# A change to a kernel

A Trainium2 kernel in Tile for eight cores. Each change is traced through the code before it is run; then its result is given, and at the end why.

## The inputs

From the reference program:

~~~python
kernel_name = 'mk_adaln_d1_jaxref_r8_4649f5'
~~~

The reference program's inputs, by name, type and shape, before any split over the cores:

~~~text
L0_attn_x: bfloat16 [4, 512, 256]
L0_attn_attn_norm_w: bfloat16 [256]
L0_attn_ffn_norm_w: bfloat16 [256]
L0_attn_w_qkv: bfloat16 [768, 256]
L0_attn_w_o: bfloat16 [256, 256]
L0_attn_w_up: bfloat16 [1024, 256]
L0_attn_w_down: bfloat16 [256, 512]
L0_ffn_Wg: bfloat16 [704, 256]
L0_ffn_Wu: bfloat16 [704, 256]
L0_ffn_Wd: bfloat16 [256, 704]
L0_ffn_Wr: bfloat16 [8, 256]
L0_ffn_Ag: bfloat16 [8, 16, 256]
L0_ffn_Bg: bfloat16 [8, 704, 16]
L0_ffn_Au: bfloat16 [8, 16, 256]
L0_ffn_Bu: bfloat16 [8, 704, 16]
L0_ffn_Ad: bfloat16 [8, 16, 704]
L0_ffn_Bd: bfloat16 [8, 256, 16]
L0_c: bfloat16 [4, 256]
L0_wmod: bfloat16 [256, 1536]
~~~

## The kernel

This version passes the check below. Lines that stand in the diff are not repeated here, as marked.

~~~python
import ml_dtypes
import numpy as np
from concourse import mybir
from concourse.bass import MemoryType
BF = mybir.dt.bfloat16
F32 = mybir.dt.float32
F16 = mybir.dt.float16
ALU = mybir.AluOpType
ACT = mybir.ActivationFunctionType
AX = mybir.AxisListType
NEG = -1.0e30
EPS = 1e-5
def input_shard_spec():
    return {
        "L0_attn_x": (("core_a", "core_b"), "hbm", None),
        "L0_c": (("core_a", "core_b"), None),
    }
def _consts():
    p = np.arange(128)
    ident = np.eye(128)
    p32 = np.arange(32)
    tri = np.where(p32[None, :] > (p % 32)[:, None], NEG, 0.0)
    i32 = (p32[None, :] == (p % 32)[:, None]) * 1.0
    ones = np.ones((128, 128))
    lm = [np.where(p[None, :] > (p % 32)[:, None] + 32 * ch, NEG, 0.0) for ch in range(4)]
    half = (p // 4) % 2
    inv = 1.0 / 10000.0 ** ((p % 4) * 2 / 8.0)
    ang = inv[:, None] * p[None, :]
    cos = np.cos(ang)
    sin = np.sin(ang) * np.where(half == 1, 1.0, -1.0)[:, None]
    pm = ((p[:, None] // 8) % 4 == np.arange(4)[None, :]).astype(np.float64)
    iota = np.tile(np.repeat(np.arange(8.0), 16), (128, 1))
    bfc = np.concatenate([ident, tri, i32, ones] + lm, 1).astype(ml_dtypes.bfloat16)
    f32c = np.concatenate([cos, sin, pm, iota], 1).astype(np.float32)
    return bfc, f32c
def kernel(tc, ins, outs):
    nc = tc.nc
    V, S, G, T = nc.vector, nc.scalar, nc.gpsimd, nc.tensor
    out = outs[0]
    bfc, f32c = _consts()
    cb_d = nc.inline_tensor(bfc, name="cbf")
    cf_d = nc.inline_tensor(f32c, name="cf32")
    with (
        tc.sbuf_pool(name="w", bufs=1) as W,
        tc.sbuf_pool(name="a", bufs=1) as A,
        tc.sbuf_pool(name="r", bufs=3) as R,
        tc.psum_pool(name="ps", bufs=2) as P,
        nc.allow_non_contiguous_dma(reason="small loads"),
    ):
        def wt(name, shape, dt=BF):
# ... lines 51 to 208 stand in the diff
        rotT = at("rotT", [128, 2, 512])
        for kc in range(2):
            a = qkvT[:, kc, 0:512].rearrange("p (h s d) -> p h s d", s=2, d=4)
# ... lines 212 to 220 stand in the diff
            t1 = R.tile([128, 2, 128], F32, name="t1")
# ... lines 222 to 300 stand in the diff
            rc = R.tile([128, 32, 1], F32, name="rc")
# ... lines 302 to 380 stand in the diff
            S.activation(t8[:], d8[:], ACT.Tanh, scale=0.5)
            u8 = R.tile([128, 8], F32, name="u8")
            V.tensor_scalar(u8[:], t8[:], -1.0, 1.0, ALU.mult, ALU.add)
            V.reciprocal(u8[:], u8[:])
            e8 = R.tile([128, 8], F32, name="e8")
            V.scalar_tensor_tensor(e8[:], t8[:], 1.0, u8[:], ALU.add, ALU.mult)
            sm = R.tile([128, 1], F32, name="sm")
            V.tensor_reduce(sm[:], e8[:], AX.X, ALU.add)
            V.reciprocal(sm[:], sm[:])
# ... lines 390 to 452 stand in the diff
            cc.wait_inc(recv, 16, acquire=[every[:]])
        nc.sync.dma_start(out=out[:, :, :].rearrange("b (h k p) d -> p (b h) k d", h=2, k=2), in_=every[:].rearrange("p r (k d) -> p r k d", k=2))
~~~

## The check

Each version is built for the chip and then run in the instruction-level simulator with its race detector on. The run must end, and the outputs must be finite and agree with the reference within bounds. A version can fail by a data race, a semaphore race, a deadlock, NaN or inf, wrong values, a read of memory that it has not written, or a refusal by the build. The simulator fills memory that was never written with NaN and refuses most reads of bytes that still belong to an earlier tile. Tile gives a tile its slot at its first write; tiles of one tag take their slots in the order in which the code first writes them, while other ready work may be reordered; a deadlock over slots is found when the kernel is built.

## Change 1, to the kernel above

~~~diff
--- before.py
+++ after.py
@@ -51,158 +51,111 @@
             return W.tile(shape, dt, name=name)
         def at(name, shape, dt=BF):
             return A.tile(shape, dt, name=name)
+        def bank(dt=F32):
+            return P.tile([128, 512 if dt == F32 else 1024], dt, name="mm", bufs=4)
+        def bank2():
+            return P.tile([128, 2, 512], F32, name="s", bufs=2)
+        D = nc.sync.dma_start
+        cT = wt("cT", [128, 2])
+        D(out=cT[:], in_=ins["L0_c"][:, :].rearrange("o (k p) -> p (o k)", p=128))
         x_sb = wt("x_sb", [128, 2, 256])
-        nc.sync.dma_start(out=x_sb[:], in_=ins["L0_attn_x"][:, :, :].rearrange("o (b p) d -> p (o b) d", p=128))
+        nc.scalar.dma_start(out=x_sb[:], in_=ins["L0_attn_x"][:, :, :].rearrange("o (b p) d -> p (o b) d", p=128))
+        wmod = wt("wmod", [128, 2, 1536])
+        wsrc = ins["L0_wmod"][:, :].rearrange("(k p) n -> p k n", p=128)
+        D(out=wmod[:, :, 0:512], in_=wsrc[:, :, 0:512])
         cbf = wt("cbf", [128, 832])
-        nc.scalar.dma_start(out=cbf[:], in_=cb_d[:, :])
-        cT = wt("cT", [128, 2])
-        nc.gpsimd.dma_start(out=cT[:], in_=ins["L0_c"][:, :].rearrange("o (k p) -> p (o k)", p=128))
+        D(out=cbf[:, 0:128], in_=cb_d[:, 0:128])
         nw = wt("nw", [128, 4])
-        nc.gpsimd.dma_start(out=nw[:, 0:2], in_=ins["L0_attn_attn_norm_w"][:].rearrange("(k p) -> p k", p=128))
-        nc.gpsimd.dma_start(out=nw[:, 2:4], in_=ins["L0_attn_ffn_norm_w"][:].rearrange("(k p) -> p k", p=128))
-        wmod = wt("wmod", [128, 2, 1536])
-        nc.sync.dma_start(out=wmod[:], in_=ins["L0_wmod"][:, :].rearrange("(k p) n -> p k n", p=128))
-        cf = wt("cf", [128, 388], F32)
-        nc.scalar.dma_start(out=cf[:], in_=cf_d[:, :])
+        D(out=nw[:, 0:2], in_=ins["L0_attn_attn_norm_w"][:].rearrange("(k p) -> p k", p=128))
+        D(out=nw[:, 2:4], in_=ins["L0_attn_ffn_norm_w"][:].rearrange("(k p) -> p k", p=128))
         def load(name, key, shape, pat, **kw):
             t = wt(name, shape)
-            nc.sync.dma_start(out=t[:], in_=ins[key][:, :].rearrange(pat, **kw))
+            D(out=t[:], in_=ins[key][:, :].rearrange(pat, **kw))
             return t
         qkv_n = load("qkv_n", "L0_attn_w_qkv", [128, 6, 256], "(c p) h -> p c h", p=128)
+        cf = wt("cf", [128, 388], F32)
+        D(out=cf[:], in_=cf_d[:, :])
+        D(out=cbf[:, 128:832], in_=cb_d[:, 128:832])
+        D(out=wmod[:, :, 512:1536], in_=wsrc[:, :, 512:1536])
         wo_n = load("wo_n", "L0_attn_w_o", [128, 2, 256], "(c p) h -> p c h", p=128)
         up_n = load("up_n", "L0_attn_w_up", [128, 8, 256], "(c p) h -> p c h", p=128)
         dn_n = load("dn_n", "L0_attn_w_down", [128, 2, 512], "(c p) h -> p c h", p=128)
-        def load704(name, key, eng):
+        wr_n = wt("wr_n", [8, 256])
+        D(out=wr_n[:], in_=ins["L0_ffn_Wr"][:, :])
+        ag_n = wt("ag_n", [128, 256])
+        D(out=ag_n[:], in_=ins["L0_ffn_Ag"][:, :, :].rearrange("e r d -> (e r) d"))
+        au_n = wt("au_n", [128, 256])
+        D(out=au_n[:], in_=ins["L0_ffn_Au"][:, :, :].rearrange("e r d -> (e r) d"))
+        def load704(name, key):
             t = wt(name, [128, 6, 256])
-            eng.dma_start(out=t[:, 0:5, :], in_=ins[key][0:640, :].rearrange("(c p) h -> p c h", p=128))
-            eng.dma_start(out=t[0:64, 5, :], in_=ins[key][640:704, :])
+            D(out=t[:, 0:5, :], in_=ins[key][0:640, :].rearrange("(c p) h -> p c h", p=128))
+            D(out=t[0:64, 5, :], in_=ins[key][640:704, :])
             return t
-        wg_n = load704("wg_n", "L0_ffn_Wg", nc.sync)
-        wu_n = load704("wu_n", "L0_ffn_Wu", nc.sync)
-        wd_n = load("wd_n", "L0_ffn_Wd", [128, 2, 704], "(c p) h -> p c h", p=128)
-        ag_n = wt("ag_n", [128, 256])
-        nc.sync.dma_start(out=ag_n[:], in_=ins["L0_ffn_Ag"][:, :, :].rearrange("e r d -> (e r) d"))
-        au_n = wt("au_n", [128, 256])
-        nc.sync.dma_start(out=au_n[:], in_=ins["L0_ffn_Au"][:, :, :].rearrange("e r d -> (e r) d"))
-        wr_n = wt("wr_n", [8, 256])
-        nc.sync.dma_start(out=wr_n[:], in_=ins["L0_ffn_Wr"][:, :])
-        ad_n = wt("ad_n", [128, 704])
-        nc.sync.dma_start(out=ad_n[:], in_=ins["L0_ffn_Ad"][:, :, :].rearrange("e r d -> (e r) d"))
+        wg_n = load704("wg_n", "L0_ffn_Wg")
+        wu_n = load704("wu_n", "L0_ffn_Wu")
         def loadB(name, key):
             t = wt(name, [128, 6, 8, 16])
             for c in range(6):
                 n = 128 if c < 5 else 64
-                nc.gpsimd.dma_start(out=t[0:n, c], in_=ins[key][:, c * 128:c * 128 + n, :].rearrange("e f r -> f e r"))
+                D(out=t[0:n, c], in_=ins[key][:, c * 128:c * 128 + n, :].rearrange("e f r -> f e r"))
             return t
         bg_n = loadB("bg_n", "L0_ffn_Bg")
         bu_n = loadB("bu_n", "L0_ffn_Bu")
+        wd_n = load("wd_n", "L0_ffn_Wd", [128, 2, 704], "(c p) h -> p c h", p=128)
+        ad_n = wt("ad_n", [128, 704])
+        D(out=ad_n[:], in_=ins["L0_ffn_Ad"][:, :, :].rearrange("e r d -> (e r) d"))
         bd_n = wt("bd_n", [128, 2, 8, 16])
         for c in range(2):
-            nc.gpsimd.dma_start(out=bd_n[:, c], in_=ins["L0_ffn_Bd"][:, c * 128:c * 128 + 128, :].rearrange("e f r -> f e r"))
-        ident = cbf[:, 0:128]
+            D(out=bd_n[:, c], in_=ins["L0_ffn_Bd"][:, c * 128:c * 128 + 128, :].rearrange("e f r -> f e r"))
+        ident, tri, i32, ones = cbf[:, 0:128], cbf[:, 128:160], cbf[:, 160:192], cbf[:, 192:320]
         cosT, sinT, pm, iota = cf[:, 0:128], cf[:, 128:256], cf[:, 256:260], cf[:, 260:388]
-        idh = wt("idh", [128, 128], F16)
-        V.tensor_copy(idh[:], ident)
-        mhalf = wt("mhalf", [128, 1], F32)
-        G.memset(mhalf[:], -0.5)
-        nwf = wt("nwf", [128, 4], F32)
-        V.tensor_copy(nwf[:], nw[:])
-        flip = [0]
-        def trans(dst, srcs, scale=None, mult=None):
-            n = sum(s.shape[0] for s in srcs)
-            k = srcs[0].shape[1]
-            pt = P.tile([128, 1024], BF, name="tp")
-            o = 0
-            for s in srcs:
-                T.transpose(pt[0:k, o:o + s.shape[0]], s, ident[0:s.shape[0], 0:s.shape[0]])
-                o += s.shape[0]
-            if scale is not None:
-                V.tensor_scalar(dst, pt[0:k, 0:n], scale, None, ALU.mult)
-            elif mult is not None:
-                V.tensor_scalar(dst, pt[0:k, 0:n], mult, None, ALU.mult)
-            else:
-                flip[0] ^= 1
-                if flip[0]:
-                    S.copy(dst, pt[0:k, 0:n])
-                else:
-                    V.tensor_copy(dst, pt[0:k, 0:n])
+        def rstd(dst, var):
+            G.tensor_scalar(dst, var, EPS, -0.5, ALU.add, ALU.pow)
+        def mean_rstd(src, nm):
+            st = R.tile([128, 6], F32, name="st")
+            V.bn_stats(st[:], src)
+            mv = R.tile([128, 2], F32, name="mv" + nm)
+            V.bn_aggr(mv[:], st[:])
+            rs = R.tile([128, 1], F32, name="rs" + nm)
+            rstd(rs[:], mv[:, 1:2])
+            return mv, rs
         th = at("th", [128, 2], F32)
         S.activation(th[:], cT[:], ACT.Tanh, scale=0.5)
         sc = at("sc", [128, 2], F32)
         V.tensor_scalar(sc[:], th[:], 1.0, 0.5, ALU.add, ALU.mult)
         V.tensor_tensor(sc[:], sc[:], cT[:], ALU.mult)
-        shi = at("shi", [128, 2])
+        shi = at("shi", [128, 2], F16)
         V.tensor_copy(shi[:], sc[:])
-        slo = at("slo", [128, 2])
-        V.tensor_tensor(slo[:], sc[:], shi[:], ALU.subtract)
-        shb = at("shb", [128, 4, 128])
+        shb = at("shb", [128, 4, 128], F16)
         for k in range(2):
             V.tensor_copy(shb[:, k], shi[:, k:k + 1].to_broadcast([128, 128]))
-            V.tensor_copy(shb[:, 2 + k], slo[:, k:k + 1].to_broadcast([128, 128]))
-        mod = at("mod", [128, 6, 256], F32)
-        for n in range(3):
-            mp = P.tile([128, 512], F32, name="mm")
-            for i in range(4):
-                T.matmul(mp[:], lhsT=shb[:, i], rhs=wmod[:, i % 2, n * 512:n * 512 + 512], start=i == 0, stop=i == 3)
-            S.copy(mod[:, 2 * n:2 * n + 2].rearrange("p a b -> p (a b)"), mp[:])
-        mc = P.tile([128, 512], F32, name="mm")
-        for j, n in enumerate((3, 4)):
-            for kc in range(2):
-                for i in range(2):
-                    T.matmul(mc[:, 2 * j + kc:2 * j + kc + 1], lhsT=wmod[:, i, n * 256 + kc * 128:n * 256 + kc * 128 + 128],
-                             rhs=shi[:, i:i + 1], start=i == 0, stop=i == 1)
-        modc = at("modc", [128, 4], F32)
-        V.tensor_copy(modc[:, 0:2], mc[:, 0:2])
-        V.tensor_scalar(modc[:, 2:4], mc[:, 2:4], 1.0, None, ALU.add)
-        sa, ga, gb = mod[:, 0], mod[:, 2], mod[:, 5]
+        pmod = bank()
+        for i in range(2):
+            T.matmul(pmod[:], lhsT=shb[:, i], rhs=wmod[:, i, 0:512], start=i == 0, stop=i == 1)
+        stats = [mean_rstd(x_sb[:, b], "a") for b in range(2)]
+        idh = wt("idh", [128, 128], F16)
+        V.tensor_copy(idh[:], ident)
+        nwf = wt("nwf", [128, 4], F32)
+        G.tensor_copy(nwf[:], nw[:])
         ca1 = at("ca1", [128, 256], F32)
-        V.tensor_scalar(ca1[:], mod[:, 1], 1.0, None, ALU.add)
-        gs = {}
-        for nm, g in (("ga", ga), ("gb", gb)):
-            sg = R.tile([128, 256], F32, name="sg")
-            V.tensor_scalar(sg[:], g, 0.0, 2.0, ALU.is_ge, ALU.mult)
-            ab = R.tile([128, 256], F32, name="ab")
-            V.scalar_tensor_tensor(ab[:], g, -1.0, g, ALU.mult, ALU.max)
-            V.tensor_scalar(ab[:], ab[:], 0.25, None, ALU.max)
-            gt = at(nm, [128, 256], F32)
-            V.scalar_tensor_tensor(gt[:], sg[:], 1.0, ab[:], ALU.subtract, ALU.mult)
-            gs[nm] = gt
-        def rstd(dst, var, eps):
-            t = R.tile([128, 1], F32, name="ve")
-            V.tensor_scalar(t[:], var, eps[0], eps[1], ALU.mult, ALU.add)
-            G.tensor_tensor(dst, t[:], mhalf[:], ALU.pow)
-        def lnorm(dst, src, b):
-            st = R.tile([128, 6], F32, name="st")
-            V.bn_stats(st[:], src)
-            mv = R.tile([128, 2], F32, name="mv")
-            V.bn_aggr(mv[:], st[:])
-            rs = R.tile([128, 1], F32, name="rs")
-            rstd(rs[:], mv[:, 1:2], (1.0, EPS))
-            V.tensor_scalar(dst, src, mv[:, 0:1], rs[:], ALU.subtract, ALU.mult)
-        def rms(dst, src):
-            jk = R.tile([128, 256], F32, name="jk")
-            ss = R.tile([128, 1], F32, name="ss")
-            S.activation(jk[:], src, ACT.Square, accum_out=ss[:])
-            rs = R.tile([128, 1], F32, name="rs")
-            rstd(rs[:], ss[:], (1.0 / 256, EPS))
-            V.tensor_scalar(dst, src, rs[:], None, ALU.mult)
-        def totrans(dst, src_b):
-            pt = P.tile([128, 1024], F16, name="tp")
-            for kc in range(2):
-                T.transpose(pt[:, kc * 128:kc * 128 + 128], src_b[:, kc * 128:kc * 128 + 128], idh[:])
-            return pt
-        h = at("h", [128, 2, 256], F32)
-        hT = at("hT", [128, 2, 256], F16)
-        for b in range(2):
-            xn = R.tile([128, 256], F32, name="xn")
-            lnorm(xn[:], x_sb[:, b], b)
-            V.tensor_tensor(xn[:], xn[:], ca1[:], ALU.mult)
-            V.tensor_tensor(h[:, b], xn[:], sa, ALU.add)
-            hn = R.tile([128, 256], F16, name="hn")
-            rms(hn[:], h[:, b])
-            pt = totrans(None, hn)
-            for kc in range(2):
-                V.tensor_scalar(hT[:, kc, b * 128:b * 128 + 128], pt[:, kc * 128:kc * 128 + 128], nwf[:, kc:kc + 1], None, ALU.mult)
+        V.tensor_scalar(ca1[:], pmod[:, 256:512], 1.0, None, ALU.add)
+        flip = [0]
+        def trans(dst, srcs, mult=None, pt=None):
+            n = sum(s.shape[0] for s in srcs)
+            k = srcs[0].shape[1]
+            if pt is None:
+                pt = bank(BF)
+            o = 0
+            for s in srcs:
+                T.transpose(pt[0:k, o:o + s.shape[0]], s, ident[0:s.shape[0], 0:s.shape[0]])
+                o += s.shape[0]
+            flip[0] ^= 1
+            if mult is not None:
+                V.tensor_scalar(dst, pt[0:k, 0:n], mult, None, ALU.mult)
+            elif flip[0]:
+                S.copy(dst, pt[0:k, 0:n])
+            else:
+                V.tensor_copy(dst, pt[0:k, 0:n])
         qkvT = at("qkvT", [128, 2, 768])
         for kc in range(2):
             trans(qkvT[:, kc], [qkv_n[:, c, kc * 128:kc * 128 + 128] for c in range(6)])
@@ -212,9 +165,38 @@
             r = rotT[:, kc].rearrange("p (h s d) -> p h s d", s=2, d=4)
             for s in range(2):
                 G.tensor_copy(r[:, :, s], a[:, :, 1 - s])
+        def rms(dst, src):
+            jk = R.tile([128, 256], F32, name="jk")
+            ss = R.tile([128, 1], F32, name="ss")
+            S.activation(jk[:], src, ACT.Square, scale=1.0 / 16, accum_out=ss[:])
+            rs = R.tile([128, 1], F32, name="rsq")
+            rstd(rs[:], ss[:])
+            V.tensor_scalar(dst, src, rs[:], None, ALU.mult)
+        def to_feature(dst, ts, src, scale, bias=None):
+            pt = bank(F16)
+            for kc in range(2):
+                T.transpose(pt[:, kc * 128:kc * 128 + 128], src[:, kc * 128:kc * 128 + 128], idh[:])
+            if bias is None:
+                V.tensor_scalar(dst[:, 0, ts], pt[:, 0:128], scale[:, 0:1], None, ALU.mult)
+                S.activation(dst[:, 1, ts], pt[:, 128:256], ACT.Copy, scale=scale[:, 1:2])
+            else:
+                V.tensor_scalar(dst[:, 0, ts], pt[:, 0:128], scale[:, 0:1], bias[:, 0:1], ALU.mult, ALU.add)
+                S.activation(dst[:, 1, ts], pt[:, 128:256], ACT.Identity, scale=scale[:, 1:2], bias=bias[:, 1:2])
+        TS = [slice(0, 128), slice(128, 256)]
+        h = at("h", [128, 2, 256], F32)
+        hT = at("hT", [128, 2, 256], F16)
+        for b in range(2):
+            mv, rs = stats[b]
+            xn = R.tile([128, 256], F32, name="xn")
+            V.scalar_tensor_tensor(xn[:], x_sb[:, b], mv[:, 0:1], ca1[:], ALU.subtract, ALU.mult)
+            V.scalar_tensor_tensor(h[:, b], xn[:], rs[:], pmod[:, 0:256], ALU.mult, ALU.add)
+            hn = R.tile([128, 256], F16, name="hn")
+            rms(hn[:], h[:, b])
+            to_feature(hT, TS[b], hn, nwf[:, 0:2])
         qkT = at("qkT", [128, 4, 256], F16)
-        for c in range(4):
-            pa = P.tile([128, 512], F32, name="mm")
+        mqk = at("mqk", [128, 4, 2, 4, 128], F16)
+        for c in (2, 0, 3, 1):
+            pa = bank()
             for w, o in ((qkvT, 0), (rotT, 256)):
                 for kc in range(2):
                     T.matmul(pa[:, o:o + 256], lhsT=w[:, kc, c * 128:c * 128 + 128], rhs=hT[:, kc], start=kc == 0, stop=kc == 1)
@@ -222,79 +204,78 @@
             V.tensor_tensor(t1[:], pa[:, 0:256].rearrange("p (b t) -> p b t", b=2), cosT.unsqueeze(1).to_broadcast([128, 2, 128]), ALU.mult)
             t2 = R.tile([128, 2, 128], F32, name="t2")
             V.tensor_tensor(t2[:], pa[:, 256:512].rearrange("p (b t) -> p b t", b=2), sinT.unsqueeze(1).to_broadcast([128, 2, 128]), ALU.mult)
-            V.tensor_tensor(qkT[:, c], t1[:].rearrange("p b t -> p (b t)"), t2[:].rearrange("p b t -> p (b t)"), ALU.add)
+            E = V if c >= 2 else G
+            E.tensor_tensor(qkT[:, c], t1[:].rearrange("p b t -> p (b t)"), t2[:].rearrange("p b t -> p (b t)"), ALU.add)
+            q3 = qkT[:, c].rearrange("p (b t) -> p b t", b=2)
+            for j in range(4):
+                if c >= 2 and j < 2:
+                    V.tensor_scalar(mqk[:, c, :, j], q3, pm[:, j:j + 1], None, ALU.mult)
+                elif j >= 2:
+                    S.activation(mqk[:, c, :, j], q3, ACT.Copy, scale=pm[:, j:j + 1])
+                else:
+                    G.tensor_scalar(mqk[:, c, :, j], q3, pm[:, j:j + 1], None, ALU.mult)
         v9 = at("v9", [128, 2, 32, 9], F16)
         G.memset(v9[:], 1.0)
         for b in range(2):
-            pv = P.tile([128, 512], F32, name="mm")
-            for kc in range(2):
-                T.matmul(pv[:, 0:256], lhsT=hT[:, kc, b * 128:b * 128 + 128], rhs=qkvT[:, kc, 512:768], start=kc == 0, stop=kc == 1)
+            pv = bank()
+            for kc in range(2):
+                T.matmul(pv[:, 0:256], lhsT=hT[:, kc, TS[b]], rhs=qkvT[:, kc, 512:768], start=kc == 0, stop=kc == 1)
             S.copy(v9[:, b, :, 0:8], pv[:, 0:256].rearrange("p (h d) -> p h d", d=8))
-        mqk = at("mqk", [128, 4, 2, 4, 128], F16)
-        for c in range(4):
-            for j in range(4):
-                V.tensor_scalar(mqk[:, c, :, j], qkT[:, c].rearrange("p (b t) -> p b t", b=2), pm[:, j:j + 1], None, ALU.mult)
-        tri, i32, ones = cbf[:, 128:160], cbf[:, 160:192], cbf[:, 192:320]
+        GR = [slice(32 * g, 32 * g + 32) for g in range(4)]
         nm = at("nm", [128, 2, 2, 4, 4])
         dg = at("dg", [128, 2, 8, 4, 32])
+        def pass1(dst, b, c, ch):
+            n = 32 * ch + 32
+            for ps in GR:
+                T.matmul(dst[ps], lhsT=qkT[ps, c, b * 128 + 32 * ch:b * 128 + 32 * ch + 32], rhs=mqk[ps, 2 + c, b, :, 0:n], start=True, stop=False, skip_group_check=True)
+            d4 = dst.rearrange("p (j k) -> p j k", j=4)
+            for ps in GR:
+                T.matmul(d4[ps, :, n - 32:n], lhsT=ident[ps, ps], rhs=tri[ps].unsqueeze(1).to_broadcast([32, 4, 32]), start=False, stop=True, skip_group_check=True)
+        def rmax(dst, src, k):
+            V.tensor_reduce(dst, src.rearrange("p (j k) -> p j k", k=k), AX.X, ALU.max, negate=True)
+        def maxima(b):
+            for c in range(2):
+                xa = bank2()
+                pass1(xa[:, 0], b, c, 3)
+                rmax(nm[:, b, c, :, 3], xa[:, 0], 128)
+                pass1(xa[:, 1, 0:384], b, c, 2)
+                pass1(xa[:, 1, 384:512], b, c, 0)
+                rmax(nm[:, b, c, :, 2], xa[:, 1, 0:384], 96)
+                rmax(nm[:, b, c, :, 0], xa[:, 1, 384:512], 32)
+            xb = bank()
+            for c in range(2):
+                pass1(xb[:, 256 * c:256 * c + 256], b, c, 1)
+            V.tensor_reduce(nm[:, b, :, :, 1], xb[:].rearrange("p (c j k) -> p c j k", c=2, k=64), AX.X, ALU.max, negate=True)
+            V.tensor_tensor(dg[:, b].rearrange("p a h q -> p (a h) q"), nm[:, b].rearrange("p c j h -> p (c j h)").unsqueeze(2).to_broadcast([128, 32, 32]),
+                            i32.unsqueeze(1).to_broadcast([128, 32, 32]), ALU.mult)
+        pTs = {}
+        def probs(b, c, g2):
+            if b not in pTs:
+                pTs[b] = A.tile([128, 32, 128], F16, name="pT%d" % b)
+            pT = pTs[b]
+            s2 = bank2()
+            for gi in range(2):
+                ps = GR[g2 * 2 + gi]
+                T.matmul(s2[:, gi], lhsT=ones[ps], rhs=dg[ps, b, 4 * c:4 * c + 4].rearrange("p j h q -> p (j h q)"), start=True, stop=False, skip_group_check=True)
+            for ch in range(4):
+                for gi in range(2):
+                    ps = GR[g2 * 2 + gi]
+                    T.matmul(s2[:, gi].rearrange("p (j h q) -> p j h q", j=4, h=4)[:, :, ch], lhsT=cbf[ps, 320 + 128 * ch:448 + 128 * ch],
+                             rhs=i32[ps].unsqueeze(1).to_broadcast([32, 4, 32]), start=False, stop=False, skip_group_check=True)
+            for gi in range(2):
+                ps = GR[g2 * 2 + gi]
+                T.matmul(s2[:, gi], lhsT=qkT[ps, 2 + c, TS[b]], rhs=mqk[ps, c, b], start=False, stop=True, skip_group_check=True)
+            h0 = c * 16 + g2 * 8
+            S.activation(pT[:, h0:h0 + 8].rearrange("p a k -> p (a k)"), s2[:].rearrange("p a k -> p (a k)"), ACT.Exp, scale=8 ** -0.5)
         ctxT = at("ctxT", [128, 2, 256], F16)
         woT = at("woT", [128, 2, 256])
-        for kc in range(2):
-            trans(woT[:, kc], [wo_n[:, c, kc * 128:kc * 128 + 128] for c in range(2)])
         upT = at("upT", [128, 2, 1024])
-        for kc in range(2):
-            trans(upT[:, kc], [up_n[:, c, kc * 128:kc * 128 + 128] for c in range(8)])
         dnT = at("dnT", [128, 4, 256])
-        trans(dnT[:].rearrange("p a b -> p (a b)"), [dn_n[:, o, f * 128:f * 128 + 128] for f in range(4) for o in range(2)])
         x2 = at("x2", [128, 2, 256], F32)
         x2T = at("x2T", [128, 2, 256], F16)
-        GR = [slice(32 * g, 32 * g + 32) for g in range(4)]
-        for b in range(2):
-            def pass1(dst, c, ch):
-                n = 32 * ch + 32
-                for ps in GR:
-                    T.matmul(dst[ps], lhsT=qkT[ps, c, b * 128 + 32 * ch:b * 128 + 32 * ch + 32], rhs=mqk[ps, 2 + c, b, :, 0:n], start=True, stop=False, skip_group_check=True)
-                d4 = dst.rearrange("p (j k) -> p j k", j=4)
-                for ps in GR:
-                    T.matmul(d4[ps, :, n - 32:n], lhsT=ident[ps, ps], rhs=tri[ps].unsqueeze(1).to_broadcast([32, 4, 32]), start=False, stop=True, skip_group_check=True)
-            def rmax(src, ch, k):
-                V.tensor_reduce(nm[:, b, :, :, ch], src.rearrange("p c (j k) -> p c j k", k=k), AX.X, ALU.max, negate=True)
-            x0 = P.tile([128, 2, 512], F32, name="s", bufs=2)
-            for c in range(2):
-                pass1(x0[:, c], c, 3)
-            rmax(x0[:], 3, 128)
-            x1 = P.tile([128, 2, 512], F32, name="s", bufs=2)
-            for c in range(2):
-                pass1(x1[:, c, 0:384], c, 2)
-                pass1(x1[:, c, 384:512], c, 0)
-            rmax(x1[:, :, 0:384], 2, 96)
-            rmax(x1[:, :, 384:512], 0, 32)
-            x2_ = P.tile([128, 2, 512], F32, name="s", bufs=2)
-            for c in range(2):
-                pass1(x2_[:, 0, 256 * c:256 * c + 256], c, 1)
-            rmax(x2_[:, 0].rearrange("p (c n) -> p c n", c=2), 1, 64)
-            V.tensor_tensor(dg[:, b].rearrange("p a h q -> p (a h) q"), nm[:, b].rearrange("p c j h -> p (c j h)").unsqueeze(2).to_broadcast([128, 32, 32]),
-                            i32.unsqueeze(1).to_broadcast([128, 32, 32]), ALU.mult)
-        for b in range(2):
-            ts = slice(b * 128, b * 128 + 128)
-            pT = R.tile([128, 32, 128], F16, name="pT", bufs=2)
-            for c in range(2):
-                for g2 in range(2):
-                    s2 = P.tile([128, 2, 512], F32, name="s", bufs=2)
-                    for gi in range(2):
-                        ps = GR[g2 * 2 + gi]
-                        T.matmul(s2[:, gi], lhsT=ones[ps], rhs=dg[ps, b, 4 * c:4 * c + 4].rearrange("p j h q -> p (j h q)"), start=True, stop=False)
-                    for ch in range(4):
-                        for gi in range(2):
-                            ps = GR[g2 * 2 + gi]
-                            T.matmul(s2[:, gi].rearrange("p (j h q) -> p j h q", j=4, h=4)[:, :, ch], lhsT=cbf[ps, 320 + 128 * ch:448 + 128 * ch],
-                                     rhs=i32[ps].unsqueeze(1).to_broadcast([32, 4, 32]), start=False, stop=False, skip_group_check=True)
-                    for gi in range(2):
-                        ps = GR[g2 * 2 + gi]
-                        T.matmul(s2[:, gi], lhsT=qkT[ps, 2 + c, ts], rhs=mqk[ps, c, b], start=False, stop=True)
-                    h0 = c * 16 + g2 * 8
-                    S.activation(pT[:, h0:h0 + 8].rearrange("p a k -> p (a k)"), s2[:].rearrange("p a k -> p (a k)"), ACT.Exp, scale=8 ** -0.5)
-            cx = P.tile([128, 512], F32, name="mm")
+        def context(b):
+            pT = pTs[b]
+            cx = bank()
             for hh in range(32):
                 T.matmul(cx[:, hh * 9:hh * 9 + 9], lhsT=pT[:, hh], rhs=v9[:, b, hh], start=True, stop=True)
             cx3 = cx[:, 0:288].rearrange("p (h d) -> p h d", d=9)
@@ -302,79 +283,114 @@
             V.reciprocal(rc[:], cx3[:, :, 8:9])
             cn = R.tile([128, 256], F16, name="cn")
             V.tensor_tensor(cn[:].rearrange("p (h d) -> p h d", d=8), cx3[:, :, 0:8], rc[:].to_broadcast([128, 32, 8]), ALU.mult)
-            pt = totrans(None, cn)
-            V.tensor_copy(ctxT[:, :, ts], pt[:, 0:256].rearrange("p (k t) -> p k t", k=2))
-            po = P.tile([128, 512], F32, name="mm")
-            for kc in range(2):
-                T.matmul(po[:, 0:256], lhsT=ctxT[:, kc, ts], rhs=woT[:, kc], start=kc == 0, stop=kc == 1)
+            pt = bank(F16)
+            for kc in range(2):
+                T.transpose(pt[:, kc * 128:kc * 128 + 128], cn[:, kc * 128:kc * 128 + 128], idh[:])
+            V.tensor_copy(ctxT[:, :, TS[b]], pt[:, 0:256].rearrange("p (k t) -> p k t", k=2))
+            po = bank()
+            for kc in range(2):
+                T.matmul(po[:, 0:256], lhsT=ctxT[:, kc, TS[b]], rhs=woT[:, kc], start=kc == 0, stop=kc == 1)
             V.tensor_tensor(x2[:, b], h[:, b], po[:, 0:256], ALU.add)
             hn = R.tile([128, 256], F16, name="hn")
             rms(hn[:], x2[:, b])
-            pt = totrans(None, hn)
-            for kc in range(2):
-                V.tensor_scalar(x2T[:, kc, ts], pt[:, kc * 128:kc * 128 + 128], nwf[:, 2 + kc:3 + kc], None, ALU.mult)
-        gT = at("gT", [128, 2, 704])
-        uT = at("uT", [128, 2, 704])
-        for dst, src in ((gT, wg_n), (uT, wu_n)):
-            for kc in range(2):
-                trans(dst[:, kc], [src[0:(128 if c < 5 else 64), c, kc * 128:kc * 128 + 128] for c in range(6)])
-        arT = at("arT", [128, 2, 264])
+            to_feature(x2T, TS[b], hn, nwf[:, 2:4])
+        maxima(0)
+        probs(0, 0, 0)
+        probs(0, 0, 1)
+        maxima(1)
+        probs(0, 1, 0)
+        probs(0, 1, 1)
         for kc in range(2):
-            ks = slice(kc * 128, kc * 128 + 128)
-            trans(arT[:, kc], [ag_n[:, ks], au_n[:, ks], wr_n[:, ks]])
-        bgT = at("bgT", [128, 704])
-        buT = at("buT", [128, 704])
-        for dst, src in ((bgT, bg_n), (buT, bu_n)):
-            trans(dst[:], [src[0:(128 if c < 5 else 64), c].rearrange("p e r -> p (e r)") for c in range(6)], mult=2.0)
-        wdT = at("wdT", [128, 6, 256])
-        trans(wdT[:, 0:4].rearrange("p a b -> p (a b)"), [wd_n[:, o, f * 128:f * 128 + 128] for f in range(4) for o in range(2)])
-        trans(wdT[:, 4], [wd_n[:, o, 512:640] for o in range(2)])
-        trans(wdT[0:64, 5], [wd_n[:, o, 640:704] for o in range(2)])
-        adT = at("adT", [128, 6, 128])
-        trans(adT[:, 0:5].rearrange("p a b -> p (a b)"), [ad_n[:, f * 128:f * 128 + 128] for f in range(5)])
-        trans(adT[0:64, 5], [ad_n[:, 640:704]])
-        bdT = at("bdT", [128, 256])
-        trans(bdT[:], [bd_n[:, c].rearrange("p e r -> p (e r)") for c in range(2)], mult=2.0)
+            trans(woT[:, kc], [wo_n[:, c, kc * 128:kc * 128 + 128] for c in range(2)])
+        context(0)
+        for c in range(2):
+            for g2 in range(2):
+                probs(1, c, g2)
+        context(1)
+        V.tensor_tensor(sc[:], sc[:], shi[:], ALU.subtract)
+        for k in range(2):
+            V.tensor_copy(shb[:, 2 + k], sc[:, k:k + 1].to_broadcast([128, 128]))
+        gs = []
+        for o in (512, 1280):
+            pg = bank()
+            for i in range(4):
+                T.matmul(pg[:, 0:256], lhsT=shb[:, i], rhs=wmod[:, i % 2, o:o + 256], start=i == 0, stop=i == 3)
+            gr = R.tile([128, 256], F32, name="gr")
+            S.copy(gr[:], pg[:, 0:256])
+            sg = R.tile([128, 256], F32, name="sg")
+            G.tensor_scalar(sg[:], gr[:], 0.0, 2.0, ALU.is_ge, ALU.mult)
+            G.tensor_scalar(sg[:], sg[:], -1.0, None, ALU.add)
+            ab = R.tile([128, 256], F32, name="ab")
+            V.scalar_tensor_tensor(ab[:], gr[:], -1.0, gr[:], ALU.mult, ALU.max)
+            V.tensor_scalar(ab[:], ab[:], 0.25, None, ALU.max)
+            gt = at("gate%d" % o, [128, 256], F32)
+            G.tensor_tensor(gt[:], sg[:], ab[:], ALU.mult)
+            gs.append(gt)
+        ga, gb = gs
+        mc = bank()
+        for j, n in enumerate((3, 4)):
+            for kc in range(2):
+                for i in range(2):
+                    T.matmul(mc[:, 2 * j + kc:2 * j + kc + 1], lhsT=wmod[:, i, n * 256 + kc * 128:n * 256 + kc * 128 + 128],
+                             rhs=shi[:, i:i + 1], start=i == 0, stop=i == 1)
+        modc = at("modc", [128, 4], F32)
+        V.tensor_copy(modc[:, 0:2], mc[:, 0:2])
+        V.tensor_scalar(modc[:, 2:4], mc[:, 2:4], 1.0, None, ALU.add)
+        for kc in range(2):
+            trans(upT[:, kc], [up_n[:, c, kc * 128:kc * 128 + 128] for c in range(8)])
+        trans(dnT[:].rearrange("p a b -> p (a b)"), [dn_n[:, o, f * 128:f * 128 + 128] for f in range(4) for o in range(2)])
         aT = at("aT", [128, 4, 256], F16)
-        for f in range(4):
-            pg = P.tile([128, 512], F32, name="mm")
-            for o, fo in ((0, f), (256, 4 + f)):
-                for kc in range(2):
-                    T.matmul(pg[:, o:o + 256], lhsT=upT[:, kc, fo * 128:fo * 128 + 128], rhs=x2T[:, kc], start=kc == 0, stop=kc == 1)
-            sg = R.tile([128, 256], F32, name="slu")
-            S.activation(sg[:], pg[:, 0:256], ACT.Silu)
-            V.scalar_tensor_tensor(aT[:, f], sg[:], 2.0 ** -6, pg[:, 256:512], ALU.mult, ALU.mult)
+        xg = at("xg", [128, 2, 256], F32)
         x3 = at("x3", [128, 2, 256], F32)
         h2T = at("h2T", [128, 2, 256], F16)
-        lg = at("lg", [128, 2, 8], F32)
         oh = at("oh", [128, 2, 2, 128])
         ow = at("ow", [128, 2, 2, 128])
-        for b in range(2):
-            ts = slice(b * 128, b * 128 + 128)
-            pd = P.tile([128, 512], F32, name="mm")
+        def mlp(b):
+            G.tensor_tensor(xg[:, b], x2[:, b], ga[:], ALU.mult)
+            G.tensor_tensor(xg[:, b], xg[:, b], x_sb[:, b], ALU.add)
             for f in range(4):
-                T.matmul(pd[:, 0:256], lhsT=aT[:, f, ts], rhs=dnT[:, f], start=f == 0, stop=f == 3)
+                pg = bank()
+                for o, fo in ((0, f), (128, 4 + f)):
+                    for kc in range(2):
+                        T.matmul(pg[:, o:o + 128], lhsT=upT[:, kc, fo * 128:fo * 128 + 128], rhs=x2T[:, kc, TS[b]], start=kc == 0, stop=kc == 1)
+                sg = R.tile([128, 128], F32, name="slu")
+                S.activation(sg[:], pg[:, 0:128], ACT.Silu)
+                V.scalar_tensor_tensor(aT[:, f, TS[b]], sg[:], 2.0 ** -6, pg[:, 128:256], ALU.mult, ALU.mult)
+            pd = bank()
+            for f in range(4):
+                T.matmul(pd[:, 0:256], lhsT=aT[:, f, TS[b]], rhs=dnT[:, f], start=f == 0, stop=f == 3)
             t = R.tile([128, 256], F32, name="t3")
-            V.scalar_tensor_tensor(t[:], pd[:, 0:256], 64.0, x2[:, b], ALU.mult, ALU.add)
-            V.tensor_tensor(t[:], t[:], gs["ga"][:], ALU.mult)
-            V.tensor_tensor(x3[:, b], t[:], x_sb[:, b], ALU.add)
+            V.scalar_tensor_tensor(t[:], pd[:, 0:256], 64.0, ga[:], ALU.mult, ALU.mult)
+            V.tensor_tensor(x3[:, b], t[:], xg[:, b], ALU.add)
+            mv, rs = mean_rstd(x3[:, b], "b")
             hn = R.tile([128, 256], F16, name="hn")
-            lnorm(hn[:], x3[:, b], b)
-            pt = totrans(None, hn)
-            for kc in range(2):
-                V.tensor_scalar(h2T[:, kc, ts], pt[:, kc * 128:kc * 128 + 128], modc[:, 2 + kc:3 + kc], modc[:, kc:kc + 1], ALU.mult, ALU.add)
-            pl = P.tile([128, 512], F32, name="mm")
-            for kc in range(2):
-                T.matmul(pl[:, 0:8], lhsT=h2T[:, kc, ts], rhs=arT[:, kc, 256:264], start=kc == 0, stop=kc == 1)
-            V.tensor_copy(lg[:, b], pl[:, 0:8])
+            V.tensor_scalar(hn[:], x3[:, b], mv[:, 0:1], rs[:], ALU.subtract, ALU.mult)
+            to_feature(h2T, TS[b], hn, modc[:, 2:4], modc[:, 0:2])
+        zT = at("zT", [128, 2, 2, 128], F16)
+        zm = at("zm", [128, 2, 2, 2, 128])
+        mw = at("mw", [128, 2, 2, 128])
+        def router(b):
+            pl = bank()
+            for kc in range(2):
+                T.matmul(pl[:, 0:8], lhsT=h2T[:, kc, TS[b]], rhs=arT[:, kc, 256:264], start=kc == 0, stop=kc == 1)
             m8 = R.tile([128, 8], F32, name="m8")
-            V.max(m8[:], lg[:, b])
+            V.max(m8[:], pl[:, 0:8])
             ix = R.tile([128, 8], mybir.dt.uint32, name="ix")
-            V.max_index(ix[:], m8[:], lg[:, b])
+            V.max_index(ix[:], m8[:], pl[:, 0:8])
             ixf = R.tile([128, 8], F32, name="ixf")
             V.tensor_copy(ixf[:], ix[:])
             for k in range(2):
                 V.tensor_scalar(oh[:, b, k], iota, ixf[:, k:k + 1], None, ALU.is_equal)
+            pz = bank()
+            for i in range(2):
+                for kc in range(2):
+                    T.matmul(pz[:, i * 128:i * 128 + 128], lhsT=arT[:, kc, i * 128:i * 128 + 128], rhs=h2T[:, kc, TS[b]], start=kc == 0, stop=kc == 1)
+            S.copy(zT[:, b].rearrange("p a b -> p (a b)"), pz[:, 0:256])
+            pm1 = bank()
+            for k in range(2):
+                T.matmul(pm1[:, k * 128:k * 128 + 128], lhsT=oh[:, b, k], rhs=ident, start=True, stop=True)
+            V.tensor_tensor(zm[:, b], pm1[:, 0:256].rearrange("p (k t) -> p k t", k=2).unsqueeze(1).to_broadcast([128, 2, 2, 128]),
+                            zT[:, b].unsqueeze(2).to_broadcast([128, 2, 2, 128]), ALU.mult)
             d8 = R.tile([128, 8], F32, name="d8")
             V.tensor_scalar(d8[:], m8[:], m8[:, 0:1], None, ALU.subtract)
             t8 = R.tile([128, 8], F32, name="t8")
@@ -390,63 +406,81 @@
             V.tensor_scalar(e8[:, 0:2], e8[:, 0:2], sm[:], None, ALU.mult)
             for k in range(2):
                 V.tensor_scalar(ow[:, b, k], iota, ixf[:, k:k + 1], e8[:, k:k + 1], ALU.is_equal, ALU.mult)
-        zT = at("zT", [128, 2, 256])
-        pz = P.tile([128, 512], F32, name="mm")
-        for i in range(2):
-            for kc in range(2):
-                T.matmul(pz[:, i * 256:i * 256 + 256], lhsT=arT[:, kc, i * 128:i * 128 + 128], rhs=h2T[:, kc], start=kc == 0, stop=kc == 1)
-        S.copy(zT[:].rearrange("p a b -> p (a b)"), pz[:])
-        mw = at("mw", [128, 2, 256])
-        zm = at("zm", [128, 2, 2, 256])
-        for src, wh in ((oh, 0), (ow, 1)):
-            pm2 = P.tile([128, 512], F32, name="mm")
-            for b in range(2):
-                for k in range(2):
-                    T.matmul(pm2[:, k * 256 + b * 128:k * 256 + b * 128 + 128], lhsT=src[:, b, k], rhs=ident, start=True, stop=True)
-            if wh:
-                S.copy(mw[:].rearrange("p a b -> p (a b)"), pm2[:])
-            else:
-                for i in range(2):
-                    V.tensor_tensor(zm[:, i], pm2[:].rearrange("p (k t) -> p k t", k=2), zT[:, i].unsqueeze(1).to_broadcast([128, 2, 256]), ALU.mult)
-        hb = at("hb", [128, 6, 256])
-        hs = at("hs", [128, 6, 512])
-        for f in range(6):
-            n = 128 if f < 5 else 64
-            fs = slice(f * 128, f * 128 + n)
-            pb = P.tile([128, 512], F32, name="mm")
-            for i, w in enumerate((gT, uT)):
-                for kc in range(2):
-                    T.matmul(pb[0:n, i * 256:i * 256 + 256], lhsT=w[:, kc, fs], rhs=h2T[:, kc], start=kc == 0, stop=kc == 1)
-            sg = R.tile([128, 256], F32, name="slu")
-            S.activation(sg[0:n], pb[0:n, 0:256], ACT.Silu)
-            V.tensor_tensor(hb[0:n, f], sg[0:n], pb[0:n, 256:512], ALU.mult)
-            pk = P.tile([128, 2, 512], F32, name="s", bufs=2)
-            for i, (w, lb) in enumerate(((gT, bgT), (uT, buT))):
-                for kc in range(2):
-                    T.matmul(pk[0:n, i], lhsT=w[:, kc, fs], rhs=h2T[:, kc].unsqueeze(1).to_broadcast([128, 2, 256]), start=kc == 0, stop=False)
-                T.matmul(pk[0:n, i], lhsT=lb[:, fs], rhs=zm[:, i].rearrange("p k t -> p (k t)"), start=False, stop=True)
-            sk = R.tile([128, 512], F32, name="slk")
-            S.activation(sk[0:n], pk[0:n, 0], ACT.Silu)
-            V.tensor_tensor(hs[0:n, f], sk[0:n], pk[0:n, 1], ALU.mult)
-        pzd = P.tile([128, 512], F32, name="mm")
-        for f in range(6):
-            n = 128 if f < 5 else 64
-            T.matmul(pzd[:], lhsT=adT[0:n, f], rhs=hs[0:n, f], start=f == 0, stop=f == 5)
-        zd = at("zd", [128, 2, 256])
-        V.tensor_tensor(zd[:].rearrange("p a b -> p (a b)"), pzd[:], mw[:].rearrange("p a b -> p (a b)"), ALU.mult)
+            pm2 = bank()
+            for k in range(2):
+                T.matmul(pm2[:, k * 128:k * 128 + 128], lhsT=ow[:, b, k], rhs=ident, start=True, stop=True)
+            S.copy(mw[:, b].rearrange("p a b -> p (a b)"), pm2[:, 0:256])
+        gT = at("gT", [128, 2, 704])
+        uT = at("uT", [128, 2, 704])
+        arT = at("arT", [128, 2, 264])
+        bgT = at("bgT", [128, 704])
+        buT = at("buT", [128, 704])
+        wdT = at("wdT", [128, 6, 256])
+        adT = at("adT", [128, 6, 128])
+        bdT = at("bdT", [128, 256])
+        mlp(0)
+        for kc in range(2):
+            ks = slice(kc * 128, kc * 128 + 128)
+            trans(arT[:, kc], [ag_n[:, ks], au_n[:, ks], wr_n[:, ks]])
+        router(0)
+        mlp(1)
+        router(1)
+        for dst, src in ((gT, wg_n), (uT, wu_n)):
+            for kc in range(2):
+                trans(dst[:, kc], [src[0:(128 if c < 5 else 64), c, kc * 128:kc * 128 + 128] for c in range(6)])
+        for dst, src in ((bgT, bg_n), (buT, bu_n)):
+            trans(dst[:], [src[0:(128 if c < 5 else 64), c].rearrange("p e r -> p (e r)") for c in range(6)], mult=2.0)
+        trans(adT[:, 0:5].rearrange("p a b -> p (a b)"), [ad_n[:, f * 128:f * 128 + 128] for f in range(5)])
+        trans(adT[0:64, 5], [ad_n[:, 640:704]])
+        trans(wdT[:, 0:4].rearrange("p a b -> p (a b)"), [wd_n[:, o, f * 128:f * 128 + 128] for f in range(4) for o in range(2)])
+        trans(wdT[:, 4], [wd_n[:, o, 512:640] for o in range(2)])
+        trans(wdT[0:64, 5], [wd_n[:, o, 640:704] for o in range(2)])
+        trans(bdT[:], [bd_n[:, c].rearrange("p e r -> p (e r)") for c in range(2)], mult=2.0)
+        hb = at("hb", [128, 2, 6, 128])
+        hs = at("hs", [128, 2, 6, 256])
         mine = at("mine", [128, 2, 256])
         every = at("every", [128, 8, 512])
-        for b in range(2):
-            ts = slice(b * 128, b * 128 + 128)
-            pf = P.tile([128, 512], F32, name="mm")
+        def moe(b):
+            pzd = bank()
             for f in range(6):
                 n = 128 if f < 5 else 64
-                T.matmul(pf[:, 0:256], lhsT=hb[0:n, f, ts], rhs=wdT[0:n, f], start=f == 0, stop=False)
+                fs = slice(f * 128, f * 128 + n)
+                pk = bank2()
+                pb = pk[:, 0]
+                for i, w in enumerate((gT, uT)):
+                    for kc in range(2):
+                        T.matmul(pb[0:n, i * 128:i * 128 + 128], lhsT=w[:, kc, fs], rhs=h2T[:, kc, TS[b]], start=kc == 0, stop=kc == 1)
+                for i, lb in enumerate((bgT, buT)):
+                    T.matmul(pk[0:n, 1, 256 * i:256 * i + 256], lhsT=lb[:, fs], rhs=zm[:, b, i].rearrange("p k t -> p (k t)"), start=True, stop=False, skip_group_check=True)
+                if n == 128:
+                    b16 = R.tile([128, 2, 128], F16, name="b16")
+                    S.copy(b16[:].rearrange("p a b -> p (a b)"), pb[:, 0:256])
+                    for i in range(2):
+                        T.matmul(pk[0:n, 1, 256 * i:256 * i + 256], lhsT=idh[:], rhs=b16[:, i].unsqueeze(1).to_broadcast([128, 2, 128]), start=False, stop=True, skip_group_check=True)
+                else:
+                    for i, w in enumerate((gT, uT)):
+                        for kc in range(2):
+                            T.matmul(pk[0:n, 1, 256 * i:256 * i + 256], lhsT=w[:, kc, fs], rhs=h2T[:, kc, TS[b]].unsqueeze(1).to_broadcast([128, 2, 128]), start=False, stop=kc == 1, skip_group_check=True)
+                sg = R.tile([128, 128], F32, name="slu")
+                S.activation(sg[0:n], pb[0:n, 0:128], ACT.Silu)
+                V.tensor_tensor(hb[0:n, b, f], sg[0:n], pb[0:n, 128:256], ALU.mult)
+                sk = R.tile([128, 256], F32, name="slk")
+                S.activation(sk[0:n], pk[0:n, 1, 0:256], ACT.Silu)
+                V.tensor_tensor(hs[0:n, b, f], sk[0:n], pk[0:n, 1, 256:512], ALU.mult)
+                T.matmul(pzd[:, 0:256], lhsT=adT[0:n, f], rhs=hs[0:n, b, f], start=f == 0, stop=f == 5)
+            pf = bank()
+            for f in range(6):
+                n = 128 if f < 5 else 64
+                T.matmul(pf[:, 0:256], lhsT=hb[0:n, b, f], rhs=wdT[0:n, f], start=f == 0, stop=False)
+            zd = R.tile([128, 2, 128], BF, name="zd")
+            V.tensor_tensor(zd[:].rearrange("p a b -> p (a b)"), pzd[:, 0:256], mw[:, b].rearrange("p a b -> p (a b)"), ALU.mult)
             for k in range(2):
-                T.matmul(pf[:, 0:256], lhsT=zd[:, k, ts], rhs=bdT[:], start=False, stop=k == 1)
+                T.matmul(pf[:, 0:256], lhsT=zd[:, k], rhs=bdT[:], start=False, stop=k == 1)
             t = R.tile([128, 256], F32, name="t3")
-            V.tensor_tensor(t[:], pf[:, 0:256], gs["gb"][:], ALU.mult)
+            V.tensor_tensor(t[:], pf[:, 0:256], gb[:], ALU.mult)
             V.tensor_tensor(mine[:, b], t[:], x3[:, b], ALU.add)
+        for b in range(2):
+            moe(b)
         with tc.collective(replica_groups=[list(range(8))], shared_outs=[every[:]], sems=1) as cc:
             (recv,) = cc.sems
             cc.remote_dma_broadcast_einops(every[:], mine[:].rearrange("p a b -> p (a b)"), remote_sem=recv, repeat="R p f -> S p R f")
~~~

### Trace

1. The hunks, in order.
- Loads: all on `nc.sync` except `x_sb` on `nc.scalar`; `wmod` and `cbf` arrive in pieces. New `bank()` (tag `mm`, bufs 4) and `bank2()` (tag `s`, bufs 2).
- Modulation: `shi`/`shb` become F16; `pmod` stays in PSUM and is read directly; `rstd` is one GpSimd instruction; statistics are hoisted.
- `rms`, `to_feature` and the qk loop: some work moves to GpSimd and ScalarE.
- Attention: `maxima`, `probs`, `context` become functions; `pT0`, `pT1` live in `A`.
- Gates are computed late, with lo halves written into `shb[:, 2 + k]`.
- `mlp`, `router` and `moe` run per `b`; `zm`, `mw`, `hb`, `hs` are reshaped.
- In `moe`, gate and up low-rank sums share one bank, `pk[:, 1]`.

2. PSUM space. `mm` has 4 slots of 2048 B, 4 banks. `s` has 2 slots of 2 x 2048 B, 4 banks. The total is exactly 8 banks. A BF or F16 `bank` has 1024 two-byte elements, also 2048 B.

3. Does a long-lived slot block `mm`? `pmod` is first written before the `trans` calls, and last read in the `h` loop at b=1. Meanwhile `qkvT` uses two slots in turn and `to_feature` one more; three slots rotate past `pmod`, and a fifth `mm` tile cannot reuse its slot until the b=1 read. That order: `pmod`(0), trans(1), trans(2), b=0 feature(3), b=1 feature takes a freed slot. Even under strict rotation back to slot 0, the b=1 read of `pmod` needs `xn` and `rs`, not the later tile, and comes earlier in code. In `moe`, `pzd` is held over the f loop while only `s` tiles rotate; then `pf` takes another `mm` slot. No cycle appears.

4. Modulation values. `pmod[:, 0:256]` is the shift and 256:512 the scale. `xn = (x - mean) * ca1`, then `* rs + pmod[:, 0:256]`: the same expression as before, reordered. Both operands respect one PSUM input per VectorE instruction. `shb[:, 2 + k]` is unwritten at `pmod`, whose loop reads only i = 0, 1; both gate loops, which read i = 2, 3, follow the copies of the residual in code. `sc` minus `shi` is the right residual, and `shi` is left alone for `mc`.

5. GpSimd operands. `rstd` takes `mv` or `ss`, both SBUF. The mask writes use `qkT` and `pm`, SBUF. `sg` is made from `gr`, an SBUF copy of PSUM. No GpSimd operand sits in PSUM. The Trainium skill does not say whether GpSimd accepts add followed by pow in this form; the removed code used pow there with two tensors.

6. Attention groups. In `maxima`, `xa[:, 1]` holds ch=2 in columns 0:384, then ch=0 in 384:512. Does the second start damage the first? `pass1` issues start, then the `tri` adds, for all quadrants before returning, so the ch=2 group is finished when ch=0 starts; clearing bits does not clear data. `xb` likewise finishes c=0 before c=1. In `probs`, gi=0 and gi=1 are separate banks of `s2`, each with one start. Sums intact.

7. `mlp` and `router`. `x3 = 64*pd*ga + (x2*ga + x_sb)` equals the earlier form. `pg` finishes columns 0:128 before starting 128:256. `pl` is read only by VectorE with `m8` in SBUF. `arT` is transposed before `router(0)`, `upT`/`dnT` before `mlp(0)`, the remaining weights before `moe`. Names are bound when the functions are called.

8. `moe`, first trip: b=0, f=0, n=128. `pb` is bank 0 of `pk`; gate 0:128 and up 128:256 each complete over kc before the next start. Sound.

Bank 1 next. `for i, lb in enumerate((bgT, buT))` issues `T.matmul(pk[0:n, 1, 256 * i:256 * i + 256], ..., start=True, stop=False, skip_group_check=True)`. At i=0 columns 0:256 receive the gate low-rank product and their bits are set. At i=1 start is True again, same bank, same four quadrants. Is clearing limited to columns 256:512? The Trainium skill's PSUM page says a first matmul clears the bits over the whole 2 KiB bank on every quadrant written, whatever bytes it writes, and that two groups open together there cannot both use it. Columns 0:256 keep data but lose their bits; 256:512 get theirs set.

Then `T.matmul(pk[0:n, 1, 256 * i:256 * i + 256], lhsT=idh[:], rhs=b16..., start=False, stop=True, skip_group_check=True)`. At i=0 the bits are clear, so the base value overwrites the gate low-rank product. At i=1 the bits are set and the base is added. Matmul order on TensorE is program order, so the i=0 add comes after both starts.

9. Middle trip f=3 is identical. Last trip f=5, n=64: quadrants 0 and 1. After two starts, gate kc=0 overwrites, sets the bits, and kc=1 adds to it; the low-rank gate term is lost again while up keeps its term. All six chunks and both values of `b` are affected. The removed code put gate in `pk[0:n, 0]` and up in `pk[0:n, 1]`, separate banks, so the hazard is new. `skip_group_check=True` silences a check and changes no bits.

10. Does it reach the output? `sk = Silu(pk[0:n, 1, 0:256])` now holds the base gate without the expert part; `hs` feeds `pzd`, `zd` and `pf`, then `mine`. The values are finite and written. The base path `hb` is unaffected, so the error lives in the expert correction, multiplied by a gate of at least 0.25 in magnitude. The input scale is not printed; the 2^-6 guard on `aT` suggests large weights, where this term would not be small.

11. Remaining places. `zm` as `[b, i, k, t]` matches its read `zm[:, b, i]`; `zd[:, k]` matches `mw[:, b]` as (k, t). `b16` is written in full before use. The collective tail still sees `mine` as 512 columns. In SBUF `xg` adds 2048 B, `pT` stays at 2 x 8192 B.

12. Weighing. Slots, orders and operands close. The shared-bank double start is deterministic, raises no error and drops the gate's low-rank term for every expert token, so wrong finite values are expected. The residual doubt is whether that term is large enough against the bounds.

Verdict before the run: it gives wrong values (chance of passing: 17 in 100).

### Result

The version was refused by the build.

~~~text
AssertionError: tensor_scalar on nc.gpsimd: op0=add and op1=pow must each be one of bypass, add, subtract, mult, max, min, is_equal, is_gt, is_ge, is_le, is_lt, the Pool engine's TENSOR_SCALAR op set (neuron-cc: NCC_IXCG966 "Instruction engine check failed (Pool)"; a bit-vector op pair is a Vector-engine-only form there, NCC_IBIR766). not_equal and the bit-vector ops run on nc.vector.tensor_scalar; divide, pow, mod and abs_max on neither engine's tensor_scalar
~~~

## Trying a fix

The message refuses `G.tensor_scalar(dst, var, EPS, -0.5, ALU.add, ALU.pow)` in `rstd`: op0=add is in the listed set, op1=pow is not, and neither engine's tensor_scalar takes it. Step 5 left that form open. The change replaced a tensor_tensor pow against `mhalf` with this line. This repair supplies the add and the power separately. An add-only GpSimd tensor_scalar followed by the earlier tensor_tensor pow does so in one place for all callers and keeps the work on GpSimd. The other printed GpSimd tensor_scalar calls use only mult, add and is_ge. The refusal also hid the fault of steps 8 and 9: in `moe` the start at i=1 clears the bits of the open group in columns 0:256. Each group there has to finish before the next one starts, so `b16` is copied first and the two loops become one.

~~~diff
--- before.py
+++ after.py
@@ -110,6 +110,10 @@
         ident, tri, i32, ones = cbf[:, 0:128], cbf[:, 128:160], cbf[:, 160:192], cbf[:, 192:320]
         cosT, sinT, pm, iota = cf[:, 0:128], cf[:, 128:256], cf[:, 256:260], cf[:, 260:388]
+        mhalf = wt("mhalf", [128, 1], F32)
+        G.memset(mhalf[:], -0.5)
         def rstd(dst, var):
-            G.tensor_scalar(dst, var, EPS, -0.5, ALU.add, ALU.pow)
+            ve = R.tile([128, 1], F32, name="ve")
+            G.tensor_scalar(ve[:], var, EPS, None, ALU.add)
+            G.tensor_tensor(dst, ve[:], mhalf[:], ALU.pow)
         def mean_rstd(src, nm):
             st = R.tile([128, 6], F32, name="st")
@@ -451,13 +455,12 @@
                     for kc in range(2):
                         T.matmul(pb[0:n, i * 128:i * 128 + 128], lhsT=w[:, kc, fs], rhs=h2T[:, kc, TS[b]], start=kc == 0, stop=kc == 1)
-                for i, lb in enumerate((bgT, buT)):
-                    T.matmul(pk[0:n, 1, 256 * i:256 * i + 256], lhsT=lb[:, fs], rhs=zm[:, b, i].rearrange("p k t -> p (k t)"), start=True, stop=False, skip_group_check=True)
                 if n == 128:
                     b16 = R.tile([128, 2, 128], F16, name="b16")
                     S.copy(b16[:].rearrange("p a b -> p (a b)"), pb[:, 0:256])
-                    for i in range(2):
+                for i, (w, lb) in enumerate(((gT, bgT), (uT, buT))):
+                    T.matmul(pk[0:n, 1, 256 * i:256 * i + 256], lhsT=lb[:, fs], rhs=zm[:, b, i].rearrange("p k t -> p (k t)"), start=True, stop=False, skip_group_check=True)
+                    if n == 128:
                         T.matmul(pk[0:n, 1, 256 * i:256 * i + 256], lhsT=idh[:], rhs=b16[:, i].unsqueeze(1).to_broadcast([128, 2, 128]), start=False, stop=True, skip_group_check=True)
-                else:
-                    for i, w in enumerate((gT, uT)):
+                    else:
                         for kc in range(2):
                             T.matmul(pk[0:n, 1, 256 * i:256 * i + 256], lhsT=w[:, kc, fs], rhs=h2T[:, kc, TS[b]].unsqueeze(1).to_broadcast([128, 2, 128]), start=False, stop=kc == 1, skip_group_check=True)
~~~

The power returns to a form the passing kernel built with, and add alone is in the listed set. In `moe` the i=1 start now clears only the bits of a finished sum, so both low-rank terms stay. New space is small: `mhalf` and three small `ve` slots; PSUM is unchanged. The order of the `mm` and `s` tiles is unchanged. What remains is another build rule behind the first refusal, or the bounds against the F16 modulation. Chance of passing: 77 in 100.

The patched version passed the check.

The run confirms that the kernel builds and passes with both hunks; the patched version was not run on a chip. The `rstd` hunk cures the refused form and gives up the single-instruction `rstd`. The `moe` hunk follows the bank rule, but no run tested it alone, so it is not proven necessary for the check. With n = 128 it gives up issuing the up low-rank product while the copy into `b16` is pending.

## Why change 1 failed

The build holds a GpSimd `tensor_scalar` to that instruction's own set of ALU ops, and `pow` is not in it; the set is known here only from the message. Before the change the power was taken by `G.tensor_tensor(dst, t[:], mhalf[:], ALU.pow)`, another instruction kind, after a VectorE multiply and add.

The build never reached `moe`. The rule there is the PSUM page's: bits are cleared per bank and quadrant, so two sums open together in one bank and quadrant cannot both begin with a start. Separate banks, or finishing one sum first, avoid it; so does a start on only the first matmul issued there when the sums use disjoint columns. The try's sentence that each group has to finish first was therefore too strict. The removed code gave each its own bank.

On a chip. The build refuses this version, so no program exists and nothing reaches a chip.

The trace in hindsight. Step 5 reached the deciding line but did not settle it. It remarked that "the removed code used pow there with two tensors" and left the add/pow pair open. Step 12 then claimed "Slots, orders and operands close" and expected wrong finite values, so the verdict named the wrong kind of failure: no value was ever computed. The removed `rstd` was the printed clue: it kept a `mhalf` tile and a second instruction for `pow`. The change swapped the instruction kind, which showed that legality was unproven.

The finding of steps 8 and 9 stands by the Trainium skill's PSUM page, though no run had that double start with a legal `rstd`.

Step 3's slot walk holds: the `mm` tiles up to the `h` loop are `pmod`, the two `qkvT` transposes and one `to_feature` bank per `b`. Its conclusion of no cycle agrees with the patched version, which keeps that order and builds.

To carry over. When a change puts an ALU op into a `tensor_scalar` on GpSimd, by fusing two instructions or otherwise, check each ALU op against that instruction's own op set; `pow` in a GpSimd `tensor_tensor` does not carry over.
